# A change to a kernel

A Trainium2 kernel in raw Bass. Each change is traced through the code before it is run; then its result is given, and at the end why.

## The inputs

From the reference program:

~~~python
kernel_name = 'mk_decoder_preln_d1_seqx_r2_8773e6'
~~~

The reference program's inputs, by name, type and shape:

~~~text
x: float32 [8, 100, 512]
ctx_1024: float32 [8, 722, 512]
mask_SxS2_ik0: int32 [100, 722]
L0_attn_Wg: float32 [512, 512]
L0_attn_bg: float32 [512]
L0_attn_Wv: float32 [512, 512]
L0_attn_bv: float32 [512]
L0_attn_Wd: float32 [512, 512]
L0_attn_bd: float32 [512]
L0_xattn_Wq: float32 [512, 512]
L0_xattn_Wk: float32 [512, 512]
L0_xattn_Wv: float32 [512, 512]
L0_ffn_w_gate: float32 [2048, 512]
L0_ffn_w_up: float32 [2048, 512]
L0_ffn_w_down: float32 [512, 2048]
~~~

## The kernel

This version passes the check below. Parts that the changes do not touch are left out, as marked.

~~~python
from contextlib import ExitStack
import concourse.bass as bass
from concourse import mybir
ALU = mybir.AluOpType
ACT = mybir.ActivationFunctionType
AX = mybir.AxisListType
F32 = mybir.dt.float32
BF16 = mybir.dt.bfloat16
I16 = mybir.dt.int16
I32 = mybir.dt.int32
U8 = mybir.dt.uint8
F32R = mybir.dt.float32r
RADD = bass.bass_isa.ReduceOp.add
P = 128
LN_EPS = 1e-5
CLIP_EPS = 1e-5
MASKED = -1e30
def decoder_layer(nc, x, ctx_rows, ctx_cols, mask, WgT, bg, WvT, bv, WdT, bd, Wq, Wk, WxvT,
                  w_gateT, w_upT, w_downT, out):
    B, S, D = x.shape
    T = ctx_rows.shape[1]
    I = w_gateT.shape[1]
    KD = D // P
    KI = I // P
    HB = B // 2
    HC = HB * S
    TT = (T + P - 1) // P
    TR = T - (TT - 1) * P
    TH = T // 2
    NC = I // 512
    QC = I * D // P // 2048
    SCALE = float(D) ** -0.5
    assert T % 2 == 0 and TH < 512 and HC <= 512
    ROW_PARTS = ((P, 0, 3), (P, 3, TT - 1), (TR, TT - 1, TT))
    ABS_AT = {1: [(0, 0), (0, 1)], 2: [(1, 0), (1, 1)], 3: [(1, 2), (1, 3)]}
    ABS_V = {1: [(0, 2), (0, 3)]}
    ABS_COUNT = [2, 6, 10]
    ROUND_AT = {2: [(0, 0), (0, 1)], 3: [(0, 2), (0, 3)], 5: [(1, 0)]}
    assert QC == 4 and KD == 4 and HB == 4
    with ExitStack() as ctx:
        def sb(name, shape, dt):
            return ctx.enter_context(nc.sbuf_tensor(name, shape, dt))
        def sem(name):
            return ctx.enter_context(nc.semaphore(name))
# ... lines 45 to 69 left out
        hm4 = col[0:S, 20:20 + NC]
        mask_raw = maskbias[0:S, :].bitcast(I32)
        QF = KD // 2
# ... lines 73 to 79 left out
            def __init__(self, start, length):
                self.start, self.end, self.here = start, start + length, start
            def at(self, name, shape, dt, over=None):
                n = size[dt]
                for k in shape[1:]:
                    n *= k
                if over is not None:
                    return nc.alloc_sbuf_tensor_at(name, shape, dt, offset=over)
                n = (n + 31) // 32 * 32
                off = self.here
                self.here += n
                assert self.here <= self.end, (name, self.here - self.end)
                return nc.alloc_sbuf_tensor_at(name, shape, dt, offset=off)
            def back(self):
                self.here = self.start
        at0 = slab
        def region(length):
            nonlocal at0
            r = Region(at0, length)
            at0 += length
            return r
# ... lines 101 to 167 left out
        tt = [r_raw.at(f"tt{i}", [P, 512], F32) for i in range(2)]
        hid = r_raw.at("hid", [P, I], F32)
# ... lines 170 to 174 left out
        ups = [r_w.at(f"ups{i}", [P, 512], F32) for i in range(2)]
        hid_last = r_w.at("hid_last", [P, I], F32)
        psS = ctx.enter_context(nc.psum_tensor("psS", [P, 2, 512], F32))
        bank = [psS[:, 0, :], psS[:, 1, :]]
        bank += [ctx.enter_context(nc.psum_tensor(f"bank{i}", [P, 512], F32))[:, :] for i in range(2, 8)]
# ... lines 180 to 261 left out
        h3T_ready = sem("h3T_ready")
        gate_mm = sem("gate_mm")
        up_mm = sem("up_mm")
        t_ready = sem("t_ready")
        pg_ready = sem("pg_ready")
        up_copied = sem("up_copied")
        hid_ready = sem("hid_ready")
        hid_ready_p = sem("hid_ready_p")
        hq_step = sem("hq_step")
        hsc_ready = sem("hsc_ready")
        hqi_ready = sem("hqi_ready")
        hqb_ready = sem("hqb_ready")
        hid_turned = sem("hid_turned")
        hidT_ready = sem("hidT_ready")
        down_mm = sem("down_mm")
        res_ready = sem("res_ready")
        passed = sem("passed")
        LN3 = 10
        HQ = NC + 4
        TW = [(0, T // 2 + T // 2 % 2), (T // 2 + T // 2 % 2, T)]
        PT_PARTS = ((0, P, 3), (3, P, TT - 4), (TT - 1, TR, 1))
        tern = [w_gate, w_up, w_down]
        over_down = w_down[:, :, :].rearrange("p a b -> p (a b)").bitcast(F32)
        def raw_chunk(m, c):
            if m == 1 and c < 2:
                return over_down[:, c * 2048:(c + 1) * 2048]
            if m == 1:
                return raw_rest[:, (c - 2) * 2048:(c - 1) * 2048]
            return raw0[:, c * 2048:(c + 1) * 2048]
        def tern_chunk(m, c):
            return tern[m][:, :, :].rearrange("p a b -> p (a b)")[:, c * 2048:(c + 1) * 2048]
        def gu_bank(f, c):
            if isinstance(f, int) and f == B - 1:
                return ((bank[0], bank[1]), (bank[2], bank[4]), (bank[3], bank[5]), (bank[0], bank[1]))[c]
            return bank[2 + c % 2], bank[4 + c % 2]
        def cols_of(e):
            return slice(e * P, (e + 1) * P)
        def as_f32(t):
            return t.bitcast(F32)
        block = ctx.enter_context(nc.Block())
        @block.sync
        def _(sp):
            def load_x(h):
                sp.dma_start(x1[0:S, h * HB:(h + 1) * HB, :],
                             x[h * HB:(h + 1) * HB].rearrange("b s d -> s b d")).then_inc(x_in[h], 16)
            load_x(0)
            for k in range(KD):
                sp.dma_start(w_q[:, k, :], Wq[cols_of(k), :]).then_inc(qk_in[k], 16)
                sp.dma_start(w_k[:, k, :], Wk[cols_of(k), :]).then_inc(qk_in[k], 16)
            for i, w in enumerate((WgT, WvT, WdT)):
                sp.dma_start(w_raw[:, i, :, :], w.rearrange("(k p) e -> p k e", p=P)).then_inc(sru_w_in[i], 16)
            load_x(1)
            for j, bb in enumerate((bg, bv, bd)):
                sp.dma_start(bias[:, j, :], bb).then_inc(bias_in, 16)
            wT = [w.rearrange("(k p) o -> p k o", p=P) for w in (w_gateT, w_upT, w_downT)]
# ... lines 317 to 324 left out
            def of_batch(t, b, what):
                return t[b] if isinstance(b, int) else t[bass.ds(b, 1), :, :].rearrange(f"o {what} -> (o {what.split()[0]}) {what.split()[1]}")
            def load_ctx_cols(b, hf):
                t0, t1 = TW[hf]
                sp.dma_start(ctxT_raw[:, :, t0:t1],
                             of_batch(ctx_cols, b, "d t")[:, t0:t1].rearrange("(k p) t -> p k t", p=P)).then_inc(ctxT_in[hf], 16)
            def load_ctx_rows(b, par):
                full = (TT - 1) * P
                src = of_batch(ctx_rows, b, "t d")
                sp.dma_start(ctx_raw[par][:, 0:TT - 1, :], src[0:full, :].rearrange("(k p) d -> p k d", p=P)).then_inc(ctx_in[par], 16)
                sp.dma_start(ctx_raw[par][0:TR, TT - 1, :], src[full:T, :]).then_inc(ctx_in[par], 16)
            def store(f, par):
                sp.wait_ge(res_ready, f + 1)
                sp.dma_start(of_batch(out, f, "s d"), res[par][0:S, :]).then_inc(stored[par], 16)
# ... lines 339 to 344 left out
            def next_cols(b, hf):
                sp.wait_ge(s_mm[hf], b)
                load_ctx_cols(b, hf)
            def next_rows(b, par):
                sp.wait_ge(pv_mm, b - 1)
                load_ctx_rows(b, par)
# ... lines 351 to 374 left out
        def _(pool):
            pool.memset(ident[:, :], 0.0).then_inc(id_zero, 1)
            pool.memset(ident_b[:, :], 0.0).then_inc(id_zero, 1)
            pool.memset(minus_half[:, :], -0.5).then_inc(id_zero, 1)
            pool.memset(eps[:, :], LN_EPS).then_inc(id_zero, 1)
            pool.wait_ge(id_zero, 4)
            for m in (ident, ident_b):
                pool.affine_select(out=m[:, :], in_=m[:, :], compare_op=ALU.not_equal, fill=1.0, base=0,
                                   pattern=[[-1, P]], channel_multiplier=1).then_inc(consts, 1)
            def ln_rstd(n, h):
                b0 = h * HB
                pool.wait_ge(mv_ready, (n + 1) * HB)
                pool.tensor_scalar(veps[0:S, b0:b0 + HB], mv[0:S, b0:b0 + HB, 1], LN_EPS, None, ALU.add).then_inc(ve_ready, 1)
                pool.wait_ge(ve_ready, n + 1)
                pool.tensor_tensor(rstd[0:S, b0:b0 + HB], veps[0:S, b0:b0 + HB], minus_half[0:S, 0:HB],
                                   ALU.pow).then_inc(rstd_ready, 1)
            def weight_total(m):
                pool.wait_ge(wtot_ready, m + 1)
                pool.partition_all_reduce(wall[:, m:m + 1], wtot[:, m:m + 1], P, RADD).then_inc(wall_ready, 1)
            def weights_lo(e):
                for i in range(3):
                    pool.wait_ge(w_hi_ready, 3 * e + i + 1)
                    pool.tensor_tensor(w_lo[:, i, :, cols_of(e)], w_raw[:, i, :, cols_of(e)], as_f32(w_hi[:, i, :, cols_of(e)]),
                                       ALU.subtract).then_inc(w_ready_p, 1)
            def cols_lo(b, hf):
                t0, t1 = TW[hf]
                pool.wait_ge(ctxT_hi_ready[hf], b + 1)
                pool.tensor_tensor(ctxT_lo[:, :, t0:t1], ctxT_raw[:, :, t0:t1], as_f32(ctxT_hi[:, :, t0:t1]),
                                   ALU.subtract).then_inc(ctxT_ready[hf], 1)
            def rows_lo(b, par, parts=(0, 1, 2)):
                for n in parts:
                    r, j0, j1 = ROW_PARTS[n]
                    pool.wait_ge(ctx_hi_ready, 3 * b + n + 1)
                    pool.tensor_tensor(ctx_lo[par][0:r, j0:j1, :], ctx_raw[par][0:r, j0:j1, :], as_f32(ctx_hi[0:r, j0:j1, :]),
                                       ALU.subtract).then_inc(ctx_ready, 1)
            def ln3_rstd(f):
                pool.wait_ge(mv3_ready, f + 1)
                pool.tensor_tensor(veps[0:S, 0:1], mv[0:S, 0, 1:2], eps[0:S, :], ALU.add).then_inc(ve3_ready, 1)
                pool.wait_ge(ve3_ready, f + 1)
                pool.tensor_tensor(rstd[0:S, 0:1], veps[0:S, 0:1], minus_half[0:S, 0:1], ALU.pow).then_inc(rstd3_ready, 1)
            ln_rstd(0, 0)
            weights_lo(1)
# ... lines 417 to 427 left out
            cols_lo(1, 1)
            rows_lo(1, 1)
            ln3_rstd(0)
            cols_lo(2, 0)
            cols_lo(2, 1)
            cols_lo(3, 0)
            def both(b, par):
                ln3_rstd(b - 1)
                rows_lo(b, par)
                cols_lo(b + 1, 1)
                cols_lo(b + 2, 0)
            with pool.Fori(1, HB - 1) as j:
                for u in range(2):
                    both(j * 2 + u, u)
            ln3_rstd(B - 3)
            rows_lo(B - 2, 0)
            cols_lo(B - 1, 1)
            rows_lo(B - 1, 1, (0,))
            ln3_rstd(B - 2)
            rows_lo(B - 1, 1, (1, 2))
            ln3_rstd(B - 1)
            for c in range(NC - 1):
                pool.wait_ge(pg_ready, NC * (B - 1) + c + 1)
                pool.wait_ge(up_copied, c + 1)
                hc = hid_last[0:S, c * 512:(c + 1) * 512]
                pool.tensor_tensor(hc, hc, ups[c % 2][0:S, :], ALU.mult).then_inc(hid_ready_p, 1)
        @block.tensor
        def _(pe):
            pe.wait_ge(consts, 2)
            def mm3(dst, w_hi, w_lo, x_hi, x_lo, start, stop):
                pe.matmul(dst, w_lo, x_hi, start=start, stop=False)
                pe.matmul(dst, w_hi, x_lo, start=False, stop=False)
                return pe.matmul(dst, w_hi, x_hi, start=False, stop=stop)
            def turn_rows(n):
                bk = bank[6 + n % 2]
                pe.wait_ge(h_ready, n + 1)
                for k in range(KD):
                    t = pe.transpose(bk[:, k * S:(k + 1) * S], hst[n % 2][0:S, cols_of(k)], ident[0:S, 0:S])
                t.then_inc(h_turned, 1)
            def m_product(k):
                pe.wait_ge(*((qk_in[k], 32) if k == 0 else (qk_ready, 2 * k)))
                for t in range(KD):
                    if k == 0:
                        mm = pe.matmul(bank[t][:, 0:D], w_q[:, k, cols_of(t)], w_k[:, k, :], start=True, stop=False)
                    else:
                        mm = mm3(bank[t][:, 0:D], qk_hi[:, k - 1, 0, cols_of(t)], w_q_lo[:, k, cols_of(t)],
                                 qk_hi[:, k - 1, 1, :], w_k_lo[:, k, :], False, k == KD - 1)
                    if k == KD - 1:
                        mm.then_inc(m_mm, 1)
            def sru(j, i0=0, i1=3, k0=0, k1=KD):
                h, e = divmod(j, KD)
                for i in range(i0, i1):
                    if k0 > 0:
                        pass
                    elif h == 0 and e == 0:
                        pe.wait_ge(w_ready, i + 1)
                    elif h == 0:
# ... lines 485 to 507 left out
            def q_rows(h, t0, t1):
                if t0 == 0:
                    pe.wait_ge(hT_ready, B + (h + 1) * HB)
                for t in range(t0, t1):
                    if h == 0:
                        pe.wait_ge(tanh_ready, 3 * (2 * KD - 2) + t + 1)
                    elif t == 0:
                        pe.wait_ge(q_ready, KD)
                    for k in range(KD):
                        mm = mm3(bank[2 * h + t][:, 0:HC], M_hi[:, k, cols_of(t)], M_lo[:, k, cols_of(t)],
                                 hT_hi[h][:, k, :], hT_lo[h][:, k, :], k == 0, k == KD - 1)
                    mm.then_inc(q_mm, 1)
# ... lines 520 to 565 left out
            def scores(b, par, hf, k0=0, k1=KD, first=False):
                if k0 == 0:
                    pe.wait_ge(ctxT_ready[hf], b + 1)
                if first and hf == 0:
                    pe.wait_ge(*((qs_first_ready, 1) if k0 == 0 else (qs_ready, 1)))
                elif k0 == 0 and hf == 0:
                    pe.wait_ge(qs_ready, b + 1)
# ... lines 573 to 580 left out
            def turn_p(b):
                pe.wait_ge(p_ready, b + 1)
                for j in range(TT):
                    n = P if j < TT - 1 else TR
                    t = pe.transpose(psS[0:n, j // 3, (j % 3) * S:(j % 3 + 1) * S], pr[0:S, j * P:j * P + n], ident[0:S, 0:S])
                t.then_inc(p_turned, 1)
            def pv(b, par, first=False, parts=(0, 1, 2)):
                if 0 in parts:
                    pe.wait_ge(PT_ready, 3 * b + 3)
                if 0 in parts and not first:
                    pe.wait_ge(x2_ready, b)
                for n in parts:
# ... lines 593 to 599 left out
            def turn_y(b):
                pe.wait_ge(ys_ready, b + 1)
                for k in range(KD):
                    t = pe.transpose(psT[:, k * S:(k + 1) * S], ys[0:S, cols_of(k)], ident[0:S, 0:S])
                t.then_inc(y_turned, 1)
            def xv(b):
                pe.wait_ge(yT_ready, b + 1)
                for k in range(KD):
                    mm = mm3(psY[0:S, :], yT_hi[:, k, :], yT_lo[:, k, :], wx_hi[:, k, :], wx_lo[:, k, :], k == 0, k == KD - 1)
                mm.then_inc(xv_mm, 1)
            def turn_q3(f, prev):
                pe.wait_ge(q3_ready, f + 1)
                if prev:
                    pe.wait_ge(hidT_ready, 2 * f)
                for k in range(KD):
                    t = pe.transpose(psTb[:, k * S:(k + 1) * S], q3b[0:S, cols_of(k)], ident_b[0:S, 0:S])
                t.then_inc(q3_turned, 1)
            def gate_up(f, c, first=False):
                if first and c == 0:
                    pe.wait_ge(tern_ready, 2 * QC)
                if c == 0:
                    pe.wait_ge(h3T_ready, f + 1)
                last = isinstance(f, int) and f == B - 1
                if c >= 2 and not last:
                    pe.wait_ge(hid_ready, NC * f + c - 1)
                if c in (1, 2) and last:
                    pe.wait_ge(hid_ready, NC * f + c - 2)
                if c == NC - 1 and last:
                    pe.wait_ge(pg_ready, NC * f + 1)
                    pe.wait_ge(up_copied, 1)
                for n, (w, done) in enumerate(((w_gate, gate_mm), (w_up, up_mm))):
                    if c == 1 and n == 1 and not (first or last):
                        pe.wait_ge(res_ready, f)
                    for k in range(KD):
                        mm = pe.matmul(gu_bank(f, c)[n][0:S, :], h3T[:, k, :], w[:, k, c * 512:(c + 1) * 512],
                                       start=(k == 0), stop=(k == KD - 1))
                    mm.then_inc(done, 1)
            def turn_hid(f, half, to):
                last = isinstance(f, int) and f == B - 1
                pe.wait_ge(hqb_ready, f + 1 + (half if last else 0))
                for i in range(KI // 2):
                    n = half * KI // 2 + i
                    t = pe.transpose(to.bitcast(BF16)[:, i * S:(i + 1) * S], hq[0:S, cols_of(n)], ident_b[0:S, 0:S])
                t.then_inc(hid_turned, 1)
            def down(f, to):
                for i in range(KI):
                    if i % (KI // 2) == 0:
                        pe.wait_ge(hidT_ready, 2 * f + 1 + i // (KI // 2))
                    mm = pe.matmul(to[0:S, :], hidT[:, i, :], w_down[:, i, :], start=(i == 0), stop=(i == KI - 1))
                mm.then_inc(down_mm, 1)
            def both(b, f, par, npar):
# ... lines 651 to 712 left out
            for c in range(NC):
                gate_up(b, c)
            pe.wait_ge(pg_ready, NC * b + 2)
            turn_hid(f, 0, bank[2])
            turn_hid(f, 1, psT)
# ... lines 718 to 722 left out
        def _(act):
            def rows_hi(n):
                h, b = n // HB % 2, n % HB
                act.wait_ge(h_turned, n + 1)
                act.activation(hT_hi[h][:, :, b * S:(b + 1) * S], bank[6 + n % 2][:, 0:KD * S].rearrange("p (k s) -> p k s", k=KD),
                               ACT.Copy).then_inc(hT_hi_ready, 1)
            def m_hi(t):
                act.wait_ge(m_mm, t + 1)
                act.activation(M_hi[:, t, :], bank[t][:, 0:D], ACT.Copy).then_inc(m_hi_ready, 1)
            def qk_parts_hi(k):
                act.wait_ge(qk_in[k], 32)
                for i, w in enumerate((w_q, w_k)):
                    act.activation(qk_hi[:, k - 1, i, :], w[:, k, :], ACT.Copy).then_inc(qk_hi_ready, 1)
            def weights_hi(e, i0=0, i1=3):
                for i in range(i0, i1):
                    if e == 0:
                        act.wait_ge(sru_w_in[i], 16)
                    act.activation(w_hi[:, i, :, cols_of(e)], w_raw[:, i, :, cols_of(e)], ACT.Copy).then_inc(w_hi_ready, 1)
            def sru_tanh(j, i0=0, i1=3):
                e = j % KD
                if j == 0:
                    act.wait_ge(bias_halved, 2)
                else:
                    act.wait_ge(scan_ready, j)
                for i, (dst, s) in list(enumerate(((tg, 0.5), (tv, 1.0), (td, 0.5))))[i0:i1]:
                    act.wait_ge(sru_mm, 3 * j + i + 1)
                    act.activation(dst[:, :], bank[3 * (j % 2) + i][:, 0:HC], ACT.Tanh,
                                   bias=bias[:, i, e:e + 1], scale=s).then_inc(tanh_ready, 1)
            def weight_abs(m, c):
                if c == 0:
                    act.wait_ge(raw_in[m], 16 if m != 1 else 16 * QC)
                if m == 2 and c == 0:
                    act.wait_ge(rounded, QC + 1)
                if m == 2 and c >= 2:
                    act.wait_ge(wabs, ABS_COUNT[m] - 4 + c - 1)
                act.activation(tern_chunk(m, c % 2 if m == 2 else c), raw_chunk(m, c), ACT.Abs, accum_out=wsum[:, m, c:c + 1]).then_inc(wabs, 1)
            qk_parts_hi(1)
            qk_parts_hi(2)
# ... lines 761 to 788 left out
            def cols_hi(b, hf):
                t0, t1 = TW[hf]
                act.wait_ge(ctxT_in[hf], b * 16 + 16)
                act.activation(ctxT_hi[:, :, t0:t1], ctxT_raw[:, :, t0:t1], ACT.Copy).then_inc(ctxT_hi_ready[hf], 1)
            def ctx_rows_hi(b, par, n, parts=(0, 1, 2)):
                act.wait_ge(ctx_in[par], n * 32 + 32)
                if not (isinstance(b, int) and b == 0):
                    act.wait_ge(pv_mm, b)
                for r, j0, j1 in (ROW_PARTS[i] for i in parts):
                    act.activation(ctx_hi[0:r, j0:j1, :], ctx_raw[par][0:r, j0:j1, :], ACT.Copy).then_inc(ctx_hi_ready, 1)
            def q_copy(h, t):
                act.wait_ge(q_mm, h * KD + t + 1)
                act.activation(qT[:, t, h * HC:(h + 1) * HC], bank[2 * h + t][:, 0:HC], ACT.Copy).then_inc(q_ready, 1)
            def first_q_hi(dst, k0, k1, done):
                act.wait_ge(q_ready, k1)
                act.activation(dst, qT[:, k0:k1, 0:S], ACT.Copy).then_inc(done, 1)
            def q_hi(b, par, first=False):
                if not first:
                    act.wait_ge(s_mm[1], b - 1)
                act.activation(qs_hi[par][:, :, :], qT[:, :, bass.ds(b * S, S)], ACT.Copy).then_inc(qs_hi_ready, 1)
            def softmax(b, first=False):
                act.wait_ge(nmax_ready, b + 1)
                if not first:
                    act.wait_ge(p_turned, b)
                act.activation(pr[0:S, :], sm[0:S, :], ACT.Exp, bias=nmax, scale=SCALE, accum_out=rsum).then_inc(p_ready, 1)
            def p_hi(b, first=False):
                act.wait_ge(p_turned, b + 1)
                if not first:
                    act.wait_ge(pv_mm, b)
                for j0, n, k in PT_PARTS:
                    c0 = (j0 % 3) * S
                    act.activation(PT_hi[0:n, j0:j0 + k, :], psS[0:n, j0 // 3, c0:c0 + k * S].rearrange("p (k s) -> p k s", k=k),
                                   ACT.Copy).then_inc(PT_hi_ready, 1)
            def scale_y(b, first=False):
                act.wait_ge(pv_mm, b + 1)
                act.wait_ge(rinv_ready, b + 1)
                if not first:
                    act.wait_ge(y_turned, b)
                act.activation(ys[0:S, :], psY[0:S, :], ACT.Copy, scale=rinv).then_inc(ys_ready, 1)
            def y_hi(b, first=False):
                act.wait_ge(y_turned, b + 1)
                if not first:
                    act.wait_ge(xv_mm, b)
                act.activation(yT_hi[:, :, :], psT[:, 0:KD * S].rearrange("p (k s) -> p k s", k=KD), ACT.Copy).then_inc(yT_hi_ready, 1)
            def tanh_gate(f, c, par, first=False):
                if c == 0:
                    act.wait_ge(sg_ready, f + 1)
                act.wait_ge(gate_mm, NC * f + c + 1)
                if not (first and c < 2):
                    act.wait_ge(pg_ready, NC * f + c - 1)
                act.activation(tt[c % 2][0:S, :], gu_bank(f, c)[0][0:S, :], ACT.Tanh, scale=sg[par]).then_inc(t_ready, 1)
            def copy_up(c):
                if c == 0:
                    act.wait_ge(s_mm[1], B)
                act.wait_ge(up_mm, NC * (B - 1) + c + 1)
                if c >= 2:
                    act.wait_ge(hid_ready_p, c - 1)
                act.activation(ups[c % 2][0:S, :], gu_bank(B - 1, c)[1][0:S, :], ACT.Copy).then_inc(up_copied, 1)
            def copy_hid(f, half, at):
                act.wait_ge(hid_turned, 2 * f + half + 1)
                if half == 0 and not (isinstance(f, int) and f == 0):
                    act.wait_ge(down_mm, f)
                act.activation(hidT[:, half * KI // 2:(half + 1) * KI // 2, :],
                               at.bitcast(BF16)[:, 0:KI // 2 * S].rearrange("p (k s) -> p k s", s=S),
                               ACT.Copy).then_inc(hidT_ready, 1)
            def both(b, f, n, par, fpar, left=2):
                p_hi(b)
                copy_hid(f - 1, 1, psT)
                ctx_rows_hi(b, par, n)
                if left > 1:
                    q_hi(b + 2, par)
                cols_hi(b + 1, 1)
                for c in range(NC):
                    tanh_gate(f, c, fpar)
                if left > 1:
                    cols_hi(b + 2, 0)
                scale_y(b)
                y_hi(b)
                if left > 1:
                    copy_hid(f, 0, bank[3])
                    softmax(b + 1)
                else:
                    ctx_rows_hi(b + 1, 1, HB - 1, (0,))
                    softmax(b + 1)
# ... lines 873 to 903 left out
            act.wait_ge(xv_in, 16)
            act.activation(wx_hi[:, :, :], wx_raw[:, :, :], ACT.Copy).then_inc(wx_hi_ready, 1)
            scale_y(0, first=True)
            ctx_rows_hi(1, 1, 0, (0,))
# ... lines 908 to 913 left out
            cols_hi(2, 1)
            q_hi(3, 1)
            scale_y(1)
            tanh_gate(0, 0, 0, first=True)
            y_hi(1)
            for c in range(1, NC):
                tanh_gate(0, c, 0, first=True)
            cols_hi(3, 0)
            softmax(2)
            copy_hid(0, 0, bank[3])
            with act.Fori(1, HB - 1) as j:
                for u in range(2):
                    b = j * 2 + u
                    both(b, b - 1, j, u, 1 - u)
            both(B - 2, B - 3, HB - 1, 0, 1, left=1)
            b, f = B - 1, B - 2
            p_hi(b)
            copy_hid(f - 1, 1, psT)
            scale_y(b)
            tanh_gate(f, 0, 0)
            y_hi(b)
            for c in range(1, NC):
                tanh_gate(f, c, 0)
            for c in range(NC):
                tanh_gate(b, c, 1)
                if c < NC - 1:
                    copy_up(c)
            copy_hid(f, 0, bank[2])
            copy_hid(f, 1, psT)
            copy_hid(b, 0, bank[3])
            copy_hid(b, 1, psT)
        @block.vector
        def _(dve):
            def ln_stats(n, b):
                dve.bn_stats(stats[0:S, b, :], x1[0:S, b, :]).then_inc(st_step, 1)
                dve.wait_ge(st_step, n + 1)
                dve.bn_aggr(mv[0:S, b, :], stats[0:S, b, :]).then_inc(mv_ready, 1)
            def normalise(n):
                b = n % B
                if n >= 2:
                    dve.wait_ge(h_turned, n - 1)
                dve.tensor_scalar(hst[n % 2][0:S, :], x1[0:S, b, :], mv[0:S, b, 0:1], rstd[0:S, b:b + 1],
                                  ALU.subtract, ALU.mult).then_inc(h_ready, 1)
            def rows_lo(n):
                h, b = n // HB % 2, n % HB
                dst = slice(b * S, (b + 1) * S)
                dve.wait_ge(hT_hi_ready, n + 1)
                dve.tensor_tensor(hT_lo[h][:, :, dst], bank[6 + n % 2][:, 0:KD * S].rearrange("p (k s) -> p k s", k=KD),
                                  as_f32(hT_hi[h][:, :, dst]), ALU.subtract).then_inc(hT_ready, 1)
            def m_lo(t):
                dve.wait_ge(m_hi_ready, t + 1)
                dve.tensor_tensor(M_lo[:, t, :], bank[t][:, 0:D], as_f32(M_hi[:, t, :]), ALU.subtract).then_inc(m_ready, 1)
            def weights_lo(e, i0, i1):
                for i in range(i0, i1):
                    dve.wait_ge(w_hi_ready, 3 * e + i + 1)
                    dve.tensor_tensor(w_lo[:, i, :, cols_of(e)], w_raw[:, i, :, cols_of(e)], as_f32(w_hi[:, i, :, cols_of(e)]),
                                      ALU.subtract).then_inc(w_ready, 1)
            def sru_scan(j):
                h, e = divmod(j, KD)
                dve.wait_ge(tanh_ready, 3 * j + 3)
                dve.scalar_tensor_tensor(tg[:, :], tg[:, :], 1.0, tv[:, :], ALU.add, ALU.mult).then_inc(xs_ready, 1)
                dve.tensor_scalar(td[:, :], td[:, :], 0.499, 0.5, ALU.mult, ALU.add).then_inc(a_raw, 1)
                dve.wait_ge(a_raw, j + 1)
                dve.memset(td[:, :].rearrange("p (b s) -> p b s", s=S)[:, :, 0:1], 0.0).then_inc(a_ready, 1)
                dve.wait_ge(a_ready, j + 1)
                dve.wait_ge(xs_ready, j + 1)
                if h > 0:
                    dve.wait_ge(scan_turned, j - KD + 1)
                dve.tensor_tensor_scan(scanT[:, e, :], td[:, :], tg[:, :], 0.0, ALU.mult, ALU.add).then_inc(scan_ready, 1)
            def add_scan(j):
                h, e = divmod(j, KD)
                dve.wait_ge(scan_turned, j + 1)
                v = x1[0:S, h * HB:(h + 1) * HB, cols_of(e)]
                dve.scalar_tensor_tensor(v, bank[6 + e % 2][0:S, :].rearrange("s (b e) -> s b e", b=HB), 0.5, v,
                                         ALU.mult, ALU.add).then_inc(x1_ready, 1)
            def weight_abs(m, c):
                dve.wait_ge(raw_in[m], 16 if m != 1 else 16 * QC)
                dve.tensor_reduce(wsum[:, m, c:c + 1], raw_chunk(m, c), AX.X, ALU.add, apply_absolute_value=True).then_inc(wabs_v, 1)
            def weight_sum(m):
                dve.wait_ge(wabs, ABS_COUNT[m])
                dve.wait_ge(wabs_v, 2)
                dve.tensor_reduce(wtot[:, m:m + 1], wsum[:, m, :], AX.X, ALU.add).then_inc(wtot_ready, 1)
            def weight_scale(m):
                dve.wait_ge(wall_ready, m + 1)
                dve.tensor_scalar(wmean[:, m:m + 1], wall[:, m:m + 1], 1.0 / (I * D), CLIP_EPS, ALU.mult, ALU.max).then_inc(wstep, 1)
                dve.wait_ge(wstep, 2 * m + 1)
                dve.reciprocal(wscale[:, m:m + 1], wmean[:, m:m + 1]).then_inc(wscale_ready, 1)
                dve.wait_ge(wscale_ready, m + 1)
                dve.reciprocal(winv[:, m:m + 1], wscale[:, m:m + 1]).then_inc(wstep, 1)
            def weight_round(m, c):
                n = m * QC + c
                dve.tensor_scalar(tern_chunk(m, c).bitcast(I16), raw_chunk(m, c), wscale[:, m:m + 1], None, ALU.mult).then_inc(rounded, 1)
                dve.wait_ge(rounded, n + 1)
                dve.tensor_scalar(tern_chunk(m, c), tern_chunk(m, c).bitcast(I16), 1.0, -1.0, ALU.min, ALU.max).then_inc(tern_ready, 1)
            def qk_parts_lo(k):
                for i, (lo, w) in enumerate(((w_q_lo, w_q), (w_k_lo, w_k))):
                    dve.wait_ge(qk_hi_ready, 2 * (k - 1) + i + 1)
                    dve.tensor_tensor(lo[:, k, :], w[:, k, :], as_f32(qk_hi[:, k - 1, i, :]), ALU.subtract).then_inc(qk_ready, 1)
# ... lines 1012 to 1032 left out
            for i in (0, 2):
                dve.tensor_scalar(bias[:, i, :], bias[:, i, :], 0.5, None, ALU.mult).then_inc(bias_halved, 1)
            dve.wait_ge(x_in[1], 16)
            for b in range(HB, B):
# ... lines 1037 to 1083 left out
            def first_cols_lo(hf):
                t0, t1 = TW[hf]
                dve.wait_ge(ctxT_hi_ready[hf], 1)
                dve.tensor_tensor(ctxT_lo[:, :, t0:t1], ctxT_raw[:, :, t0:t1], as_f32(ctxT_hi[:, :, t0:t1]),
                                  ALU.subtract).then_inc(ctxT_ready[hf], 1)
            def q_lo(b, par):
                dve.wait_ge(qs_hi_ready, b + 1)
                dve.tensor_tensor(qs_lo[par][:, :, :], qT[:, :, bass.ds(b * S, S)], as_f32(qs_hi[par][:, :, :]), ALU.subtract).then_inc(qs_ready, 1)
            def first_q_lo(dst, hi, k0, k1, hi_done, done):
                dve.wait_ge(hi_done, 1)
                dve.tensor_tensor(dst, qT[:, k0:k1, 0:S], as_f32(hi), ALU.subtract).then_inc(done, 1)
            def p_lo(b):
                for n, (j0, r, k) in enumerate(PT_PARTS):
                    c0 = (j0 % 3) * S
                    dve.wait_ge(PT_hi_ready, 3 * b + (1, 3, 3)[n])
                    dve.tensor_tensor(PT_lo[0:r, j0:j0 + k, :], psS[0:r, j0 // 3, c0:c0 + k * S].rearrange("p (k s) -> p k s", k=k),
                                      as_f32(PT_hi[0:r, j0:j0 + k, :]), ALU.subtract).then_inc(PT_ready, 1)
            def y_lo(b):
                dve.wait_ge(yT_hi_ready, b + 1)
                dve.tensor_tensor(yT_lo[:, :, :], psT[:, 0:KD * S].rearrange("p (k s) -> p k s", k=KD),
                                  as_f32(yT_hi[:, :, :]), ALU.subtract).then_inc(yT_ready, 1)
            def softmax_max(b, hf, first=False):
# ... lines 1106 to 1115 left out
                if hf == 1:
                    dve.wait_ge(sm_ready, b * 2 + 2)
                    dve.tensor_scalar(nmax, smax, -SCALE, None, ALU.mult).then_inc(nmax_ready, 1)
            def softmax_inv(b, first=False):
                dve.wait_ge(p_ready, b + 1)
                if not first:
                    dve.wait_ge(ys_ready, b)
                dve.reciprocal(rinv, rsum).then_inc(rinv_ready, 1)
            def ln3_stats(f, par):
                ln3_sum(f, par)
                ln3_mean(f, par)
            def ln3_sum(f, par):
                dve.wait_ge(xv_mm, f + 1)
                dve.tensor_tensor(x2[par][0:S, :], psY[0:S, :], x1[0:S, bass.ds(f, 1), :].rearrange("s o d -> s (o d)"),
                                  ALU.add).then_inc(x2_ready, 1)
            def ln3_mean(f, par):
                n0 = LN3 * f
                dve.wait_ge(x2_ready, f + 1)
                dve.bn_stats(stats[0:S, 0, :], x2[par][0:S, :]).then_inc(ln3_step, 1)
                dve.wait_ge(ln3_step, n0 + 1)
                dve.sem_inc(passed, 1)
                dve.bn_aggr(mv[0:S, 0, :], stats[0:S, 0, :]).then_inc(mv3_ready, 1)
            def ln3_quant(f, par, first=False):
                n0 = LN3 * f
                dve.wait_ge(rstd3_ready, f + 1)
                dve.tensor_scalar(h3[0:S, :], x2[par][0:S, :], mv[0:S, 0, 0:1], rstd[0:S, 0:1],
                                  ALU.subtract, ALU.mult).then_inc(ln3_step, 1)
                dve.wait_ge(ln3_step, n0 + 2)
                dve.tensor_reduce(am, h3[0:S, :], AX.X, ALU.max, apply_absolute_value=True).then_inc(ln3_step, 1)
                dve.wait_ge(ln3_step, n0 + 3)
                dve.tensor_scalar(am, am, CLIP_EPS, None, ALU.max).then_inc(ln3_step, 1)
                dve.wait_ge(ln3_step, n0 + 4)
                dve.reciprocal(ra, am).then_inc(ln3_step, 1)
                dve.wait_ge(ln3_step, n0 + 5)
                dve.tensor_scalar(s127, ra, 127.0, None, ALU.mult).then_inc(ln3_step, 1)
                dve.wait_ge(ln3_step, n0 + 6)
                dve.tensor_scalar(q3i[0:S, :], h3[0:S, :], s127, None, ALU.mult).then_inc(ln3_step, 1)
                dve.tensor_scalar(fac, am, 1.0 / 127.0, None, ALU.mult).then_inc(ln3_step, 1)
                dve.wait_ge(ln3_step, n0 + 7)
                if not first:
                    dve.wait_ge(q3_turned, f)
                dve.tensor_scalar(q3b[0:S, :], q3i[0:S, :], 127.0, -128.0, ALU.min, ALU.max).then_inc(q3_ready, 1)
                dve.wait_ge(ln3_step, n0 + 8)
                dve.tensor_scalar(sg[par], fac, winv[0:S, 0:1], 0.5, ALU.mult, ALU.mult).then_inc(sg_ready, 1)
                dve.tensor_scalar(cf0, fac, gu_inv[0:S, 0:1], 0.5, ALU.mult, ALU.mult).then_inc(ln3_step, 1)
                dve.wait_ge(ln3_step, n0 + 9)
                dve.tensor_scalar(cf[par], cf0, fac, None, ALU.mult).then_inc(ln3_step, 1)
            def copy_q3(f, first=False):
                dve.wait_ge(q3_turned, f + 1)
                if not first:
                    dve.wait_ge(up_mm, NC * f)
                dve.tensor_copy(h3T[:, :, :], psTb[:, 0:KD * S].rearrange("p (k s) -> p k s", k=KD)).then_inc(h3T_ready, 1)
            def hidden(f, c):
                hc = hid[0:S, c * 512:(c + 1) * 512]
                dve.wait_ge(t_ready, NC * f + c + 1)
                dve.scalar_tensor_tensor(hc, tt[c % 2][0:S, :], 1.0, gu_bank(f, c)[0][0:S, :], ALU.add, ALU.mult).then_inc(pg_ready, 1)
                if c > 1:
                    hidden_max(f, c - 1)
                dve.wait_ge(pg_ready, NC * f + c + 1)
                dve.wait_ge(up_mm, NC * f + c + 1)
                dve.tensor_tensor(hc, hc, gu_bank(f, c)[1][0:S, :], ALU.mult).then_inc(hid_ready, 1)
                if c in (1, NC - 1):
                    hidden_max(f, (0, NC - 1)[c > 1])
            def hidden_max(f, c):
                dve.wait_ge(hid_ready, NC * f + c + 1)
                dve.tensor_reduce(hm4[:, c:c + 1], hid[0:S, c * 512:(c + 1) * 512], AX.X, ALU.max,
                                  apply_absolute_value=True).then_inc(hq_step, 1)
            def last_gate(c):
                dve.wait_ge(t_ready, NC * (B - 1) + c + 1)
                if c == 0:
                    dve.wait_ge(s_mm[1], B)
                dve.scalar_tensor_tensor(hid_last[0:S, c * 512:(c + 1) * 512], tt[c % 2][0:S, :], 1.0, gu_bank(B - 1, c)[0][0:S, :],
                                         ALU.add, ALU.mult).then_inc(pg_ready, 1)
            def last_max(c):
                dve.wait_ge(hid_ready_p, c + 1)
                dve.tensor_reduce(hm4[:, c:c + 1], hid_last[0:S, c * 512:(c + 1) * 512], AX.X, ALU.max,
                                  apply_absolute_value=True).then_inc(hq_step, 1)
            def hidden_scale(f, par):
                n0 = HQ * f + NC
                dve.wait_ge(hq_step, n0)
                dve.tensor_reduce(hm, hm4, AX.X, ALU.max).then_inc(hq_step, 1)
                dve.wait_ge(hq_step, n0 + 1)
                dve.wait_ge(ln3_step, LN3 * f + LN3)
                dve.tensor_scalar(ha, hm, cf[par], CLIP_EPS, ALU.mult, ALU.max).then_inc(hq_step, 1)
                dve.wait_ge(hq_step, n0 + 2)
                dve.reciprocal(hr, ha).then_inc(hq_step, 1)
                dve.wait_ge(hq_step, n0 + 3)
                dve.tensor_scalar(hsc, hr, cf[par], 127.0, ALU.mult, ALU.mult).then_inc(hsc_ready, 1)
            def round_hidden(f, par, first=False):
                hidden_scale(f, par)
                dve.wait_ge(hsc_ready, f + 1)
                if not first:
                    dve.wait_ge(hid_turned, 2 * f)
                dve.tensor_scalar(hqi[0:S, :], hid[0:S, :], hsc, None, ALU.mult).then_inc(hqi_ready, 1)
            def clip_hidden(f, par):
                dve.tensor_scalar(fo[par], ha, winv[0:S, 2:3], 1.0 / 127.0, ALU.mult, ALU.mult).then_inc(hq_step, 1)
                dve.wait_ge(hqi_ready, f + 1)
                dve.tensor_scalar(hq[0:S, :], hqi[0:S, :], 127.0, -128.0, ALU.min, ALU.max).then_inc(hqb_ready, 1)
            def quant_hidden(f, par):
                round_hidden(f, par)
                clip_hidden(f, par)
            def result(f, par, stores, at=bank[5]):
                dve.wait_ge(down_mm, f + 1)
                dve.wait_ge(hq_step, HQ * f + HQ)
                dve.wait_ge(stored[par], 16 * (stores + 1))
                dve.scalar_tensor_tensor(res[par][0:S, :], at[0:S, :], fo[par], x2[par][0:S, :], ALU.mult, ALU.add).then_inc(res_ready, 1)
            def hidden_all(f):
                for c in range(NC):
                    hidden(f, c)
            def both(b, f, par, fpar, stores, left=2):
                ln3_stats(f, fpar)
# ... lines 1227 to 1249 left out
            dve.wait_ge(mask_in, 16)
            dve.tensor_scalar(maskbias[0:S, :], mask_raw, 0.0, MASKED, ALU.is_equal, ALU.mult).then_inc(mask_ready, 1)
            rows_lo(14)
            rows_lo(15)
# ... lines 1254 to 1269 left out
            softmax_max(1, 0)
            y_lo(0)
            softmax_max(1, 1)
            weight_round(2, 3)
            dve.wait_ge(wstep, 6)
            dve.tensor_tensor(gu_inv[:, :], winv[:, 0:1], winv[:, 1:2], ALU.mult).then_inc(wstep, 1)
            dve.wait_ge(wstep, 7)
            ln3_sum(0, 0)
# ... lines 1278 to 1282 left out
            q_lo(3, 1)
            hidden(0, 0)
            y_lo(1)
            for c in range(1, NC):
                hidden(0, c)
            softmax_max(2, 0)
            round_hidden(0, 0, first=True)
            softmax_max(2, 1)
            clip_hidden(0, 0)
            with dve.Fori(1, HB - 1) as j:
                for u in range(2):
                    b = j * 2 + u
                    both(b, b - 1, u, 1 - u, j - 1)
            both(B - 2, B - 3, 0, 1, HB - 2, left=1)
            b, f = B - 1, B - 2
            ln3_stats(f, 0)
            p_lo(b)
            softmax_inv(b)
            ln3_quant(f, 0)
            result(f - 1, 1, HB - 2)
            copy_q3(f)
            hidden(f, 0)
            y_lo(b)
            ln3_stats(b, 1)
            hidden(f, 1)
            ln3_quant(b, 1)
            copy_q3(b)
            for c in range(2, NC):
                hidden(f, c)
            last_gate(0)
            quant_hidden(f, 0)
            last_gate(1)
            last_gate(2)
            last_max(0)
            last_gate(3)
            last_max(1)
            c = NC - 1
            hc = hid_last[0:S, c * 512:(c + 1) * 512]
            dve.wait_ge(pg_ready, NC * b + c + 1)
            dve.wait_ge(up_mm, NC * b + c + 1)
            dve.tensor_tensor(hc, hc, gu_bank(b, c)[1][0:S, :], ALU.mult).then_inc(hid_ready, 1)
            last_max(2)
            dve.wait_ge(hid_ready, NC * b + 1)
            dve.tensor_reduce(hm4[:, c:c + 1], hc, AX.X, ALU.max, apply_absolute_value=True).then_inc(hq_step, 1)
            hidden_scale(b, 1)
            dve.wait_ge(hsc_ready, b + 1)
            dve.wait_ge(hid_turned, 2 * b)
            for half in range(2):
                part = slice(half * I // 2, (half + 1) * I // 2)
                dve.tensor_scalar(hqi[0:S, part], hid_last[0:S, part], hsc, None, ALU.mult).then_inc(hqi_ready, 1)
                if half == 0:
                    dve.tensor_scalar(fo[1], ha, winv[0:S, 2:3], 1.0 / 127.0, ALU.mult, ALU.mult).then_inc(hq_step, 1)
                dve.wait_ge(hqi_ready, b + 1 + half)
                dve.tensor_scalar(hq[0:S, part], hqi[0:S, part], 127.0, -128.0, ALU.min, ALU.max).then_inc(hqb_ready, 1)
            result(f, 0, HB - 1, psY)
            result(b, 1, HB - 1)
def kernel(**inputs):
    import numpy as _np
    import concourse.bacc as _bacc
    from concourse import mybir as _mybir
    from concourse.bass_utils import run_bass_kernel_spmd as _run
    a = {k: _np.asarray(v) for k, v in inputs.items()}
    def turned(name):
        return a[name].T
    def column(name):
        return a[name].reshape(-1, 128).T
# ... lines 1349 to 1368 left out
    for name, v in laid.items():
        v = _np.ascontiguousarray(v)
        arrays[f"in_{name}"] = v
        args.append(nc.dram_tensor(f"in_{name}", v.shape, _mybir.dt.from_np(v.dtype), kind="ExternalInput").ap())
    out = nc.dram_tensor("out", a["x"].shape, _mybir.dt.float32, kind="ExternalOutput").ap()
# ... lines 1374 to 1377 left out
~~~

## The check

Each version is built for the chip and then run in the instruction-level simulator with its race detector on. The run must end, and the outputs must be finite and agree with the reference within bounds. A version can fail by a data race, a semaphore race, a deadlock, NaN or inf, wrong values, a read of memory that it has not written, or a refusal by the build. The simulator fills memory that was never written with NaN and refuses most reads of bytes that still belong to an earlier tile.

## Change 1, to the kernel above

~~~diff
--- before.py
+++ after.py
@@ -280,6 +280,7 @@
         HQ = NC + 4
         TW = [(0, T // 2 + T // 2 % 2), (T // 2 + T // 2 % 2, T)]
         PT_PARTS = ((0, P, 3), (3, P, TT - 4), (TT - 1, TR, 1))
+        BY_POOL = [(B - 2, 2), (B - 2, 3), (B - 1, 0), (B - 1, 1), (B - 1, 2)]
         tern = [w_gate, w_up, w_down]
         over_down = w_down[:, :, :].rearrange("p a b -> p (a b)").bitcast(F32)
         def raw_chunk(m, c):
@@ -446,11 +447,11 @@
             ln3_rstd(B - 2)
             rows_lo(B - 1, 1, (1, 2))
             ln3_rstd(B - 1)
-            for c in range(NC - 1):
-                pool.wait_ge(pg_ready, NC * (B - 1) + c + 1)
-                pool.wait_ge(up_copied, c + 1)
-                hc = hid_last[0:S, c * 512:(c + 1) * 512]
-                pool.tensor_tensor(hc, hc, ups[c % 2][0:S, :], ALU.mult).then_inc(hid_ready_p, 1)
+            for n, (f, c) in enumerate(BY_POOL):
+                pool.wait_ge(pg_ready, NC * f + c + 1)
+                pool.wait_ge(up_copied, n + 1)
+                hc = (hid_last if f == B - 1 else hid)[0:S, c * 512:(c + 1) * 512]
+                pool.tensor_tensor(hc, hc, ups[n % 2][0:S, :], ALU.mult).then_inc(hid_ready_p, 1)
         @block.tensor
         def _(pe):
             pe.wait_ge(consts, 2)
@@ -622,11 +623,9 @@
                 last = isinstance(f, int) and f == B - 1
                 if c >= 2 and not last:
                     pe.wait_ge(hid_ready, NC * f + c - 1)
-                if c in (1, 2) and last:
-                    pe.wait_ge(hid_ready, NC * f + c - 2)
-                if c == NC - 1 and last:
-                    pe.wait_ge(pg_ready, NC * f + 1)
-                    pe.wait_ge(up_copied, 1)
+                if c >= 1 and last:
+                    pe.wait_ge(pg_ready, NC * f + c - 2)
+                    pe.wait_ge(up_copied, c)
                 for n, (w, done) in enumerate(((w_gate, gate_mm), (w_up, up_mm))):
                     if c == 1 and n == 1 and not (first or last):
                         pe.wait_ge(res_ready, f)
@@ -837,13 +836,14 @@
                 if not (first and c < 2):
                     act.wait_ge(pg_ready, NC * f + c - 1)
                 act.activation(tt[c % 2][0:S, :], gu_bank(f, c)[0][0:S, :], ACT.Tanh, scale=sg[par]).then_inc(t_ready, 1)
-            def copy_up(c):
-                if c == 0:
+            def copy_up(n):
+                f, c = BY_POOL[n]
+                if n == 0:
                     act.wait_ge(s_mm[1], B)
-                act.wait_ge(up_mm, NC * (B - 1) + c + 1)
-                if c >= 2:
-                    act.wait_ge(hid_ready_p, c - 1)
-                act.activation(ups[c % 2][0:S, :], gu_bank(B - 1, c)[1][0:S, :], ACT.Copy).then_inc(up_copied, 1)
+                act.wait_ge(up_mm, NC * f + c + 1)
+                if n >= 2:
+                    act.wait_ge(hid_ready_p, n - 1)
+                act.activation(ups[n % 2][0:S, :], gu_bank(f, c)[1][0:S, :], ACT.Copy).then_inc(up_copied, 1)
             def copy_hid(f, half, at):
                 act.wait_ge(hid_turned, 2 * f + half + 1)
                 if half == 0 and not (isinstance(f, int) and f == 0):
@@ -932,12 +932,14 @@
             scale_y(b)
             tanh_gate(f, 0, 0)
             y_hi(b)
-            for c in range(1, NC):
+            tanh_gate(f, 1, 0)
+            for c in range(2, NC):
                 tanh_gate(f, c, 0)
+                copy_up(c - 2)
             for c in range(NC):
                 tanh_gate(b, c, 1)
                 if c < NC - 1:
-                    copy_up(c)
+                    copy_up(c + 2)
             copy_hid(f, 0, bank[2])
             copy_hid(f, 1, psT)
             copy_hid(b, 0, bank[3])
@@ -1180,15 +1182,16 @@
                 dve.wait_ge(hid_ready, NC * f + c + 1)
                 dve.tensor_reduce(hm4[:, c:c + 1], hid[0:S, c * 512:(c + 1) * 512], AX.X, ALU.max,
                                   apply_absolute_value=True).then_inc(hq_step, 1)
-            def last_gate(c):
-                dve.wait_ge(t_ready, NC * (B - 1) + c + 1)
-                if c == 0:
+            def last_gate(f, c):
+                dve.wait_ge(t_ready, NC * f + c + 1)
+                if f == B - 1 and c == 0:
                     dve.wait_ge(s_mm[1], B)
-                dve.scalar_tensor_tensor(hid_last[0:S, c * 512:(c + 1) * 512], tt[c % 2][0:S, :], 1.0, gu_bank(B - 1, c)[0][0:S, :],
-                                         ALU.add, ALU.mult).then_inc(pg_ready, 1)
-            def last_max(c):
-                dve.wait_ge(hid_ready_p, c + 1)
-                dve.tensor_reduce(hm4[:, c:c + 1], hid_last[0:S, c * 512:(c + 1) * 512], AX.X, ALU.max,
+                dve.scalar_tensor_tensor((hid_last if f == B - 1 else hid)[0:S, c * 512:(c + 1) * 512], tt[c % 2][0:S, :], 1.0,
+                                         gu_bank(f, c)[0][0:S, :], ALU.add, ALU.mult).then_inc(pg_ready, 1)
+            def last_max(n):
+                f, c = BY_POOL[n]
+                dve.wait_ge(hid_ready_p, n + 1)
+                dve.tensor_reduce(hm4[:, c:c + 1], (hid_last if f == B - 1 else hid)[0:S, c * 512:(c + 1) * 512], AX.X, ALU.max,
                                   apply_absolute_value=True).then_inc(hq_step, 1)
             def hidden_scale(f, par):
                 n0 = HQ * f + NC
@@ -1301,28 +1304,31 @@
             ln3_quant(f, 0)
             result(f - 1, 1, HB - 2)
             copy_q3(f)
+            y_lo(b)
             hidden(f, 0)
-            y_lo(b)
             ln3_stats(b, 1)
             hidden(f, 1)
             ln3_quant(b, 1)
             copy_q3(b)
-            for c in range(2, NC):
-                hidden(f, c)
-            last_gate(0)
+            last_gate(f, 2)
+            hidden_max(f, 1)
+            last_gate(f, 3)
+            last_gate(b, 0)
+            last_max(0)
+            last_max(1)
             quant_hidden(f, 0)
-            last_gate(1)
-            last_gate(2)
-            last_max(0)
-            last_gate(3)
-            last_max(1)
+            last_gate(b, 1)
+            last_gate(b, 2)
+            last_max(2)
+            last_gate(b, 3)
+            last_max(3)
             c = NC - 1
             hc = hid_last[0:S, c * 512:(c + 1) * 512]
             dve.wait_ge(pg_ready, NC * b + c + 1)
             dve.wait_ge(up_mm, NC * b + c + 1)
             dve.tensor_tensor(hc, hc, gu_bank(b, c)[1][0:S, :], ALU.mult).then_inc(hid_ready, 1)
-            last_max(2)
-            dve.wait_ge(hid_ready, NC * b + 1)
+            last_max(4)
+            dve.wait_ge(hid_ready, NC * f + 3)
             dve.tensor_reduce(hm4[:, c:c + 1], hc, AX.X, ALU.max, apply_absolute_value=True).then_inc(hq_step, 1)
             hidden_scale(b, 1)
             dve.wait_ge(hsc_ready, b + 1)
~~~

### Trace

1. The diff, hunk by hunk.
 - `BY_POOL` lists five (token batch, column) pairs.
 - Pool loop: five products instead of three, on `hid` or `hid_last`, `ups[n % 2]`, `hid_ready_p`.
 - `gate_up`, last batch: its `hid_ready` waits go; for c >= 1 it waits on `pg_ready` and `up_copied`.
 - `copy_up(n)`: indexed by list position, reads `gu_bank(f, c)[1]`, writes `ups`.
 - ACT tail: `copy_up(0..1)` follow `tanh_gate(f, 2..3)`, then `copy_up(2..4)`.
 - `last_gate(f, c)`, `last_max(n)`: choose `hid` or `hid_last`.
 - DVE tail: `y_lo(b)` goes ahead of `hidden(f, 0)`; `hidden(f, 2..3)` is replaced; the final wait becomes `NC * f + 3`.

2. Sizes. `HB == 4` gives B = 8. KD = 4 gives D = 512; QC = 4 gives I = 2048, NC = 4, HQ = 8. So `BY_POOL` is (6,2), (6,3), (7,0), (7,1), (7,2), numbered 0 to 4. The tail has f = 6, b = 7.

3. Pool and `ups`. For n = 0 the product waits `pg_ready` 27 and `up_copied` 1; for n = 2, 29 and 3; for n = 4, 31 and 5. `pg_ready` after `last_gate(6, 2)` is 27, after (6,3) 28, after (7,0) 29, (7,1) 30, (7,2) 31, so each wait names its producer. Slots run 0, 1, 0, 1, 0. `copy_up(2)` overwrites slot 0 after `hid_ready_p` 1, which is product 0; `copy_up(4)` waits 3, product 2. All operands are SBUF, legal for Pool, which cannot touch PSUM. Slot reuse is ordered.

4. Does the last `gate_up` still protect its banks? Batch 6 used banks (2,4) for c = 2 and (3,5) for c = 3. Batch 7 uses (0,1), (2,4), (3,5), (0,1).
 - c = 1 waits `pg_ready` 28 + 1 - 2 = 27 and `up_copied` 1: the gate of (6,2) in bank 2 has been read by DVE, the tanh before it through `t_ready`, and bank 4 has been read by ACT.
 - c = 2 waits 28 and 2: (6,3), banks 3 and 5.
 - c = 3 waits 29 and 3: (7,0), banks 0 and 1, with `copy_up(2)` the reader of bank 1.
 The Trainium skill makes two engines in one bank and quadrant a collision even on disjoint bytes; these waits keep the PE writes behind both readers. For c = 0 nothing about banks 0 and 1 changes: `h3T_ready` 8 still follows from the DVE sequence with `p_lo(b)`. For batch 6 itself, c = 2 and c = 3 wait `hid_ready` 25 and 26, produced by `hidden(6, 0)` and `hidden(6, 1)`, both kept.

5. Does any `hid_ready` count become unreachable? Batches 0 to 5 give 24; `hidden(6, 0)` and `hidden(6, 1)` make 26; the last DVE product makes 27. The final wait `NC * f + 3` is 27, exactly that product. `hidden_max(f, 1)` waits 26. The printed removed wait sites on PE were in `gate_up`; the PE tail keeps `pg_ready` `NC * b + 2` = 30, which is `last_gate(7, 1)`, the reader of bank 2 before `turn_hid(f, 0, bank[2])`.

6. `hq_step`. For batch 6: `hidden_max(6, 0)` inside `hidden(f, 1)`, `hidden_max(f, 1)`, `last_max(0)`, `last_max(1)` make 48 + 4 = 52, which `hidden_scale` waits for. Then three steps and `fo` bring 56. For batch 7: `last_max(2)`, (3), (4) and the final reduce make 60 = 56 + 4. No batch 7 maximum is issued before `quant_hidden(f, 0)`, so `hm4` is not overwritten while batch 6 still reads it; the waits on 53 and later order that read.

7. Does `round_hidden(6)` read complete data? It reads all of `hid`. Chunks 0 and 1 are covered by DVE waits on `hid_ready` 25 and 26; chunks 2 and 3 by `last_max(0)` and `last_max(1)`, waiting `hid_ready_p` 1 and 2. The write of `hid` chunk 2 by `last_gate(6, 2)` comes after the earlier batch's read, whose completion DVE waited for through `hqi_ready`. For batch 7, chunks 0 to 2 wait `hid_ready_p` 3, 4, 5, and chunk 3 the 27.

8. `tt` slots. `tanh_gate(6, 2)` waits `pg_ready` 25, (6,3) waits 26, (7,0) waits 27, (7,1) waits 28. Each is the reader of the same slot two steps earlier, so no overwrite.

9. Are `ups` bytes free at the earlier time? `ups` and `hid_last` lie in `r_w`, whose earlier tenants are left out. The guard `s_mm[1]` >= 8 moves with n = 0 and still precedes the first ACT write. `hid_last` is first written by `last_gate(7, 0)`, keeping its own wait. The write now comes before `sg_ready` 8, so the chain through the batch 7 normalisation no longer helps; the printed guard names the scores as the last reader. Residual doubt only.

10. Deadlock, by simulation of the queues. DVE: `copy_q3(7)` waits `up_mm` 28, meaning all of batch 6 on PE, which needs only `hid_ready` 26, already issued. ACT may go on to tanh (6,2) with 25 and (6,3) with 26, with `copy_up(0)` needing `up_mm` 27. DVE then issues `last_gate(6, 2)`, `last_gate(6, 3)` and `last_gate(7, 0)`, the last needing `gate_up(7, 0)`, `h3T_ready` 8 and `t_ready` 29. ACT reaches tanh (7,0) with `pg_ready` 27. Pool has finished `ln3_rstd(7)`, fed by `ln3_stats(b)` earlier on DVE, and supplies `last_max(0)` and (1). `copy_up(2)` needs Pool's 1, `copy_up(3)` Pool's 2, `copy_up(4)` Pool's 3; none of these needs a later ACT item. PE c = 3 needs `up_copied` 3. `turn_hid(6)` then has `hqb_ready` 7. No cycle.

11. The swap of `y_lo(b)` and `hidden(f, 0)`. `y_lo` waits `yT_hi_ready` 8; ACT issues `y_hi(b)` after `tanh_gate(f, 0, 0)` and before tanh (6,1). Neither needs `hidden(6, 0)`: tanh (6,0) waits `pg_ready` 23. `y_hi` needs PE's `turn_y(b)`; if that stood behind `gate_up(6, 2)`, which waits `hid_ready` 25, a cycle would form. The PE order there is left out, so it cannot be settled; the ACT order, `y_hi` ahead of tanh (6,1), is consistent with an early `turn_y`.

12. Final tail. `copy_hid(f, 0, bank[2])` stays behind all tanh work on ACT. `result(b, 1, HB - 1)` uses bank 5, last read by `copy_up(4)`; that copy is ahead of `hid_ready_p` 5, then `hqb_ready` and the second transpose. Ordered.

13. Weighing. No fault follows from the printed lines. The riskiest new access is the batch 7 matmul into banks 2 and 4 while batch 6's third column is still being read; `pe.wait_ge(pg_ready, NC * f + c - 2)` with `pe.wait_ge(up_copied, c)` closes it. What is left is the unseen PE order around `turn_y` and the tenants of `r_w`. The forecast is a pass.

Verdict before the run: it passes the check (chance of passing: 85 in 100).

### Result

The version passed the check.

## Why change 1 passed

A near version deadlocked:

~~~text
DeadlockException: Deadlock detected!
simulate(): machine quiescent with 7 timeline(s) still parked — deadlock:
  Core 0: DVE waits for an instruction of its own.
  The program has branches, so an instruction said to be still to come may never run.
  Core 0: DVE is stuck at I-3568 (TensorReduce, kernel.py:1199): hq_step (Sem202) is 51 and must be >= 52. DVE I-3568 (TensorReduce, kernel.py:1199) would add 1, but DVE is stuck at it; 11 more instructions would add to it.
[cut]
~~~

From that version to this one:

~~~diff
--- before.py
+++ after.py
@@ -1312,4 +1312,5 @@
             copy_q3(b)
             last_gate(f, 2)
+            hidden_max(f, 1)
             last_gate(f, 3)
             last_gate(b, 0)
~~~

The easiest place to break is the count on `hq_step`. `hidden_scale(f, par)` waits for `n0 = HQ * f + NC`, and with `HQ = NC + 4` and NC = 4 that is 8 * 6 + 4 = 52 for f = 6. This rule comes from the code.

In the old loop, `hidden(f, 2)` did more than its gate and product. Its line `hidden_max(f, c - 1)` under `if c > 1:` took the maximum of chunk 1. Replacing it with `last_gate(f, 2)` drops that reduce, and neither `last_max(0)` nor `last_max(1)` makes it up: they take chunks 2 and 3.

The explicit `hidden_max(f, 1)` restores it. Batches 0 to 5 leave 48, `hidden_max(f, 0)` inside `hidden(f, 1)` makes 49, the added line 50, the two `last_max` calls 51 and 52.

The near version lacks only that line. Its message says DVE is stuck at a TensorReduce with `hq_step` at 51 needing 52: one increment short, at the reduce into `hm`. The later increments stand on the same queue behind or in that instruction, so none can release it. Lowering the wait to 51 would not be sound either: `hm4` column 1 would keep the previous batch's maximum (not run).

The trace in hindsight. The forecast was right. Step 6 decided it: it names `hidden_max(f, 1)` as one of the four increments and reaches 52, the value that the near version missed by one.

Step 10 is false where it says that batch 6 on PE "needs only `hid_ready` 26". `gate_up(6, c)` also waits for `h3T_ready` 7, and for `res_ready` 6 before the up product of column 1. Both come from DVE calls ahead of `copy_q3(b)`, `copy_q3(f)` and `result(f - 1, 1, HB - 2)`, so no cycle follows.

Steps 9 and 11 rested on left-out lines: the tenants of `r_w` and the PE order around `turn_y`. The pass settles both for the simulator's check; it settles nothing about the chip.

To carry over. When a call is replaced by a version that hands part of its work to another engine, list everything the old call did, including a reduce for the previous chunk, and recount each semaphore it incremented up to the next wait.
